# A change to a kernel

A Trainium2 kernel in Tile for eight cores. Each change is traced through the code before it is run; then its result is given, and at the end why.

## The inputs

From the reference program:

~~~python
kernel_name = 'mk_adj_resnorm_d4_adj_r2_e2d566'
~~~

The reference program's inputs, by name, type and shape, before any split over the cores:

~~~text
x: bfloat16 [4096, 128]
adj: bfloat16 [4096, 4096]
L0_gnn_W_in: bfloat16 [128, 128]
L0_gnn_W_out: bfloat16 [128, 128]
L1_gnn_t: bfloat16 [1]
L1_gnn_alpha: bfloat16 [1]
L1_gnn_W: bfloat16 [128, 128]
L1_gnn_b: bfloat16 [128]
L2_gnn_W0: bfloat16 [3, 128, 128]
L2_gnn_b0: bfloat16 [128]
L2_gnn_W1: bfloat16 [3, 128, 128]
L2_gnn_b1: bfloat16 [128]
L3_gnn_beta1: bfloat16 [1]
L3_gnn_beta2: bfloat16 [1]
~~~

## The kernel

This version passes the check below.

~~~python
import heapq
from concourse import mybir
import concourse.bass as bass
from concourse.masks import make_identity
F32 = mybir.dt.float32
BF = mybir.dt.bfloat16
OP = mybir.AluOpType
ACT = mybir.ActivationFunctionType
AX = mybir.AxisListType
NC = 8
N = 4096
R = N // NC
H = 128
NT = R // 128
EPS = 1e-5
SHIFT = 20.0
BETA_MAX = 18.0
PIECE = 0.53
LAND = 1.8
def input_shard_spec():
    return {"adj": (("core_a", "core_b", "hbm"), None)}
def kernel(tc, ins, outs):
    nc = tc.nc
    with tc.sbuf_pool(name="persist", bufs=1) as sb, tc.sbuf_pool(name="work", bufs=4) as wk, \
            tc.psum_pool(name="psum", bufs=1) as ps:
        _body(tc, nc, ins, outs, sb, wk, ps)
class Line:
    def __init__(self):
        self.now, self.n, self.heap, self.free = 0.0, 0, [], {}
    def push(self, gen, at, rank=1, want=None, n=None):
        if n is None:
            self.n += 1
            n = self.n
        heapq.heappush(self.heap, (at, rank, n, gen, want))
    def add(self, gen, after=0.0):
        self.push(gen, self.now + after)
    def run(self):
        while self.heap:
            self.now, rank, n, gen, want = heapq.heappop(self.heap)
            if want:
                free = self.free.get(want[0], 0.0)
                if free > self.now + 1e-6:
                    self.push(gen, free, rank, want, n)
                    continue
                self.free[want[0]] = self.now + want[1]
            try:
                step = next(gen)
            except StopIteration:
                continue
            if isinstance(step, tuple):
                self.push(gen, self.now, step[2], step[:2])
            else:
                self.push(gen, self.now + step)
def on(engine, hop):
    def run(us, issue, wait=True, rank=0):
        yield (engine, us, rank)
        issue()
        if wait:
            yield us + hop
    return run
V, S, T, G = on("V", 0.14), on("S", 0.16), on("T", 0.17), on("G", 0.22)
def _body(tc, nc, ins, outs, sb, wk, ps):
    ps2 = tc.psum_pool(name="psum_small", bufs=1)
    psq = ps2.__enter__()
    adj, x = ins["adj"], ins["x"]
    ve, ac, pe, gp = nc.vector, nc.scalar, nc.tensor, nc.gpsimd
    def acc(name, dt=F32, w=512):
        return ps.tile([128, w], dt, name=name, tag="acc", bufs=4)
    def pq_(name, dt=F32, w=512):
        return psq.tile([128, w], dt, name=name, tag="pq", bufs=3)
    def tp_(name, dt=BF, w=512):
        return psq.tile([128, w], dt, name=name, tag="tp", bufs=1)
    A2 = [sb.tile([128, 2, NT, R], BF, name=f"A{q}") for q in range(NT)]
    A = [A2[c // 2][:, c % 2] for c in range(NC)]
    AT = sb.tile([128, NT, NC, R], BF, name="AT")
    X0 = sb.tile([128, NC, NT, H], BF, name="X0")
    xo = sb.tile([128, NT, H], BF, name="xo")
    ident = sb.tile([128, 128], BF, name="ident")
    make_identity(nc, ident[:])
    for c in range(NC):
        if c == 1:
            pid = nc.sync.partition_id()
            nc.sync.dma_start(out=xo[:], in_=x[bass.ds(pid * R, R), :].rearrange("(p t) f -> p t f", t=NT))
        if c == 0:
            for u in range(0, NT, 2):
                nc.sync.dma_start(out=A[0][:, u:u + 2, :],
                                  in_=adj[:, 0:R].rearrange("(p t) j -> p t j", t=NT)[:, u:u + 2, :])
            continue
        if c == NC - 2:
            nc.sync.dma_start(out=X0[:], in_=x.rearrange("(c p t) f -> p c t f", c=NC, t=NT))
        nc.sync.dma_start(out=A[c],
                          in_=adj[:, c * R:(c + 1) * R].rearrange("(p t) j -> p t j", t=NT))
    def wload(name, ap):
        w = sb.tile([128, H], BF, name=name)
        nc.sync.dma_start(out=w[:], in_=ap)
        return w
    Win = wload("Win", ins["L0_gnn_W_in"][:, :])
    Wout = wload("Wout", ins["L0_gnn_W_out"][:, :])
    W1n = wload("W1n", ins["L1_gnn_W"][:, :])
    sc = sb.tile([128, 3], BF, name="sc")
    for i, nm in enumerate(["L1_gnn_alpha", "L3_gnn_beta1", "L3_gnn_beta2"]):
        nc.sync.dma_start(out=sc[:, i:i + 1], in_=ins[nm][:].unsqueeze(0).to_broadcast([128, 1]))
    b1bc = wload("b1bc", ins["L1_gnn_b"][:].unsqueeze(0).to_broadcast([128, H]))
    Wc = [[wload(f"Wc{l}{k}", ins[f"L2_gnn_W{l}"][k, :, :]) for k in range(3)] for l in range(2)]
    cb = []
    for l in range(2):
        t = sb.tile([128, H], BF, name=f"cb{l}")
        gp.memset(t[:], 0.0)
        nc.sync.dma_start(out=t[0:1, :], in_=ins[f"L2_gnn_b{l}"][:].unsqueeze(0))
        cb.append(t)
    ones = sb.tile([128, 128], BF, name="ones")
    gp.memset(ones[:], 1.0)
    mhalf = sb.tile([128, 2], F32, name="mhalf")
    gp.memset(mhalf[:], -0.5)
    def gbuf(name):
        return [sb.tile([128, NC, 258], BF, name=f"{name}{q}") for q in range(NT)]
    ga, gb_, gc = (gbuf(n) for n in ("ga", "gb", "gc"))
    G1, G2, GT, GH, GT2 = ([g[:, :, 0:H] for g in l] for l in (ga, gb_, gc, ga, gb_))
    GA = [[g[:] for g in l] for l in (gc, ga)]
    FO = [g[:, :, 0:2 * H].rearrange("p c (t f) -> p c t f", t=2) for g in gb_[:2]]
    PA = sb.tile([128, NC, R + 8], BF, name="PA")
    RA = sb.tile([128, NC, R + 8], BF, name="RA")
    nsem = 1 + 4 * 10
    with tc.collective(replica_groups=[list(range(NC))],
                       shared_outs=[g[:] for g in ga + gb_ + gc + [RA]], sems=nsem) as cc:
        semi = iter(cc.sems)
        link = [cc, semi]
        line = Line()
        arrive = {}
        def send(dst, src, key=None):
            if key is not None:
                arrive[key] = line.now + LAND
            cc, semi = link
            s = next(semi)
            inc = cc.remote_dma_broadcast_einops(dst, src, remote_sem=s, repeat="R p f -> S p R f")
            cc.wait_inc(s, inc, acquire=[dst])
        rs = sb.tile([128, NT, NC], F32, name="rs")
        with tc.manual_schedule(engines={mybir.EngineType.PE, mybir.EngineType.DVE, mybir.EngineType.Activation}):
            warm = acc("warm")
            for _ in range(16):
                pe.matmul(warm[:, 0:128], lhsT=ident[:], rhs=ident[:], start=True, stop=True)
            yps = {}
            def l0_mm(it, c):
                if it not in yps:
                    yps[it] = acc(f"yp{it}")
                for q in range(NT):
                    pe.matmul(yps[it][:, 0:128], lhsT=X0[:, c, q, :], rhs=AT[:, q, c, it * 128:(it + 1) * 128],
                              start=(q, c) == (0, 0), stop=(q, c) == (NT - 1, NC - 1))
            for c in range(NC):
                if c == NC - 1:
                    for k in range(NC - 1):
                        l0_mm(0, k)
                pts = [(tp_ if t == 3 else pq_)(f"pt{c}_{t}", BF) for t in range(NT)]
                if c == 0:
                    for t in range(NT):
                        for it in range(2):
                            pe.transpose(pts[t][:, it * 128:(it + 1) * 128], A[c][:, it, t:R:NT], ident[:])
                for t in range(NT):
                    pt = pts[t]
                    for it in range(2 if c == 0 else 0, NT):
                        pe.transpose(pt[:, it * 128:(it + 1) * 128], A[c][:, it, t:R:NT], ident[:])
                    csl = PA[:, c, R + 2 * t:R + 2 * t + 2].bitcast(F32)
                    if t % 2:
                        ac.activation(AT[:, t, c, :], pt[:], ACT.Copy, accum_out=csl)
                    else:
                        ve.tensor_scalar(AT[:, t, c, :], pt[:], 1.0, None, op0=OP.mult, op1=OP.add, accum_out=csl)
                pp = acc(f"pp{c}")
                for it in range(NT):
                    pe.matmul(pp[:], lhsT=xo[:, it, :], rhs=A[c][:, it, :], start=it == 0, stop=it == NT - 1)
                ac.activation(PA[:, c, 0:R], pp[:], ACT.Copy)
                for t in range(NT):
                    junk = wk.tile([128, R], BF, name="junk", bufs=2)
                    ve.tensor_scalar(junk[:], A[c][:, t, :], 1.0, None, op0=OP.mult, op1=OP.add,
                                     accum_out=rs[:, t, c:c + 1])
        s = next(semi)
        inc = cc.remote_dma_broadcast_einops(RA[:], PA[:], remote_sem=s, rearrange="R p S f -> S p R f")
        cc.wait_inc(s, inc, acquire=[RA[:]])
        scf = sb.tile([128, 3], F32, name="scf")
        ve.tensor_copy(out=scf[:], in_=sc[:])
        alpha = scf[:, 0:1]
        om_alpha = sb.tile([128, 1], F32, name="om_alpha")
        ve.tensor_scalar(om_alpha[:], alpha, -1.0, 1.0, op0=OP.mult, op1=OP.add)
        deg = sb.tile([128, NT], F32, name="deg")
        ve.tensor_reduce(deg[:], rs[:], axis=AX.X, op=OP.add)
        def guarded_recip(dst, d, cmp, tag):
            z = wk.tile([128, NT], F32, name=f"z{tag}")
            ve.tensor_scalar(z[:], d, 0.0, None, op0=cmp)
            u = wk.tile([128, NT], F32, name=f"u{tag}")
            if cmp == OP.is_le:
                ve.scalar_tensor_tensor(u[:], d, 0.0, z[:], op0=OP.max, op1=OP.add)
            else:
                ve.tensor_tensor(u[:], d, z[:], op=OP.add)
            ve.reciprocal(dst, u[:])
            return z
        rrow = sb.tile([128, NT], F32, name="rrow")
        guarded_recip(rrow[:], deg[:], OP.is_le, "r")
        inv1 = sb.tile([128, NT], F32, name="inv1")
        od = sb.tile([128, NT], F32, name="od")
        ve.tensor_scalar(od[:], deg[:], alpha, om_alpha[:], op0=OP.mult, op1=OP.add)
        z1 = guarded_recip(inv1[:], od[:], OP.is_equal, "o")
        ve.tensor_scalar(z1[:], z1[:], -1.0, 1.0, op0=OP.mult, op1=OP.add)
        ve.tensor_tensor(inv1[:], inv1[:], z1[:], op=OP.mult)
        cdeg = sb.tile([128, NT], F32, name="cdeg")
        ve.tensor_reduce(cdeg[:], RA[:, :, R:R + 8].bitcast(F32).rearrange("p r t -> p t r"), axis=AX.X, op=OP.add)
        rcol = sb.tile([128, NT], F32, name="rcol")
        guarded_recip(rcol[:], cdeg[:], OP.is_le, "c")
        def ln_stats(v, mv):
            st = wk.tile([128, 6], F32, name="st")
            yield from V(0.2, lambda: ve.bn_stats(st[:], v))
            yield from V(0.08, lambda: ve.bn_aggr(mv, st[:]))
        def layernorm(v, dst):
            mv = wk.tile([128, 2], F32, name="mv")
            yield from ln_stats(v, mv[:])
            va = wk.tile([128, 1], F32, name="va")
            yield from V(0.07, lambda: ve.tensor_scalar(va[:], mv[:, 1:2], EPS, None, op0=OP.add))
            rstd = wk.tile([128, 1], F32, name="rstd")
            yield from G(0.51, lambda: gp.tensor_tensor(rstd[:], va[:], mhalf[:, 0:1], op=OP.pow))
            yield from V(0.26, lambda: ve.tensor_scalar(dst, v, mv[:, 0:1], rstd[:], op0=OP.subtract, op1=OP.mult))
        def transposed(dst, src, scale=None):
            p = tp_("tp", BF, 128)[:, 0:128]
            yield from T(0.07, lambda: pe.transpose(p, src, ident[:]))
            kw = {} if scale is None else {"scale": scale}
            yield from S(0.2, lambda: ac.activation(dst, p, ACT.Copy, **kw))
        X1 = sb.tile([128, NT, H], BF, name="X1")
        X1T = sb.tile([128, NT, 128], BF, name="X1T")
        W1T = sb.tile([128, H], BF, name="W1T")
        def l0_main():
            line.add(transposed(W1T[:], W1n[:]))
            for it in range(NT):
                for c in range(NC - 1 if it == 0 else 0, NC):
                    yield from T(PIECE / 2, lambda: l0_mm(it, c), False, 1)
                line.add(l0_tail(it, yps[it]), PIECE / 2 + 0.17)
            yield from main()
        def l0_tail(it, yp):
            yT = wk.tile([128, 128], BF, name="yT")
            yield from S(0.25, lambda: ac.activation(yT[:], yp[:, 0:128], ACT.Copy))
            p1 = pq_("p1")
            yield from T(0.07, lambda: pe.matmul(p1[:, 0:128], lhsT=yT[:], rhs=Win[:], start=True, stop=True))
            v = wk.tile([128, H], F32, name="v0")
            yield from V(0.26, lambda: ve.scalar_tensor_tensor(v[:], p1[:, 0:128], rrow[:, it:it + 1], xo[:, it, :],
                                                               op0=OP.mult, op1=OP.add), False)
            while line.now < 4.0:
                yield 0.1
            p2 = pq_("p2")
            def out_side():
                for r in range(NC):
                    pe.matmul(p2[:, 0:128], lhsT=RA[:, r, it:R:NT], rhs=Wout[:], start=r == 0, stop=r == NC - 1)
            yield from T(0.55, out_side)
            v2 = wk.tile([128, H], F32, name="v2")
            yield from V(0.26, lambda: ve.scalar_tensor_tensor(v2[:], p2[:, 0:128], rcol[:, it:it + 1], v[:],
                                                               op0=OP.mult, op1=OP.add))
            yield from layernorm(v2[:], X1[:, it, :])
            send(G1[it], X1[:, it, :], ("G1", it))
            yield from transposed(X1T[:, it, :], X1[:, it, :], om_alpha[:])
        def prod(G, key, tag, feat_major, emit, pre=None):
            p = [acc(f"{tag}{it}") for it in range(NT)]
            todo = {it: list(range(NT)) for it in range(NT)}
            pq = {}
            while todo:
                pick = [(it, q) for it in todo for q in todo[it] if line.now >= arrive.get((key, q), 1e9)]
                if not pick:
                    yield 0.05
                    continue
                it, q = pick[0]
                first, last = len(todo[it]) == NT, len(todo[it]) == 1
                todo[it].remove(q)
                if last and pre:
                    pq[it] = pq_("pq")[:, 0:128]
                    yield from T(0.14, lambda: pre(it, pq[it]), False, 1)
                def some(cs):
                    for c in cs:
                        a = AT[:, q, c, it * 128:(it + 1) * 128]
                        g = G[q][:, c, :]
                        pe.matmul(p[it][:, 0:128], lhsT=g if feat_major else a, rhs=a if feat_major else g,
                                  start=first and c == 0, stop=last and c == NC - 1)
                for c in range(0, NC, 4):
                    yield from T(PIECE / 2, lambda: some(range(c, c + 4)), False, 1)
                if last:
                    del todo[it]
                    line.add(emit(it, p[it], pq.get(it)), PIECE / 2 + 0.17)
                else:
                    yield PIECE / 2 - 0.1
        X2 = sb.tile([128, NT, H], BF, name="X2")
        X2T = sb.tile([128, NT, 128], BF, name="X2T")
        def pre1(it, pq):
            pe.matmul(pq, lhsT=X1T[:, it, :], rhs=W1T[:], start=True, stop=False)
        def emit1(it, p, pq):
            y = wk.tile([128, 128], BF, name="y1")
            yield from S(0.25, lambda: ac.activation(y[:], p[:, 0:128], ACT.Copy, scale=alpha))
            yield from T(0.07, lambda: pe.matmul(pq, lhsT=y[:], rhs=W1T[:], start=False, stop=True))
            v = wk.tile([128, H], F32, name="v0")
            yield from V(0.26, lambda: ve.scalar_tensor_tensor(v[:], pq, inv1[:, it:it + 1], b1bc[:],
                                                               op0=OP.mult, op1=OP.add))
            v2 = wk.tile([128, H], F32, name="v2")
            yield from V(0.2, lambda: ve.scalar_tensor_tensor(v2[:], v[:], 0.0, X1[:, it, :], op0=OP.max, op1=OP.add))
            yield from layernorm(v2[:], X2[:, it, :])
            send(G2[it], X2[:, it, :], ("G2", it))
            yield from transposed(X2T[:, it, :], X2[:, it, :])
        Hh = sb.tile([128, NT, H], BF, name="Hh")
        HhT = sb.tile([128, NT, 128], BF, name="HhT")
        def cheb(l, Gin, kin, Gt, kt, xT, tail):
            T1 = sb.tile([128, NT, H], BF, name=f"T1_{l}")
            T1T = sb.tile([128, NT, 128], BF, name=f"T1T_{l}")
            def emit_a(it, p, _):
                yield from V(0.26, lambda: ve.tensor_copy(out=T1[:, it, :], in_=p[:, 0:128]))
                send(Gt[it], T1[:, it, :], (kt, it))
                yield from transposed(T1T[:, it, :], T1[:, it, :])
            def pre_b(it, pq):
                pe.matmul(pq, lhsT=ones[:], rhs=cb[l][:], start=True, stop=False)
                pe.matmul(pq, lhsT=xT[:, it, :], rhs=Wc[l][0][:], start=False, stop=False)
                pe.matmul(pq, lhsT=T1T[:, it, :], rhs=Wc[l][1][:], start=False, stop=False)
            def emit_b(it, p, pq):
                t2 = wk.tile([128, 128], BF, name="t2")
                yield from V(0.26, lambda: ve.scalar_tensor_tensor(t2[:], p[:, 0:128], 2.0, xT[:, it, :],
                                                                   op0=OP.mult, op1=OP.subtract))
                yield from T(0.07, lambda: pe.matmul(pq, lhsT=t2[:], rhs=Wc[l][2][:], start=False, stop=True))
                line.add(elu_exp(pq, e := wk.tile([128, H], F32, name="ee")))
                yield from tail(it, pq, e, p)
            def elu_exp(pq, e):
                m = wk.tile([128, H], F32, name="em")
                yield from S(0.25, lambda: ac.activation(m[:], pq, ACT.Relu, scale=-1.0), False)
                reads.append(pq)
                yield 0.4
                yield from S(0.2, lambda: ac.activation(e[:], m[:], ACT.Exp, scale=-1.0), False)
            yield from prod(Gin, kin, f"ca{l}_", False, emit_a)
            yield from prod(Gt, kt, f"cb{l}_", True, emit_b, pre_b)
        def tail_h(it, pq, e, p):
            r = wk.tile([128, H], F32, name="er")
            yield from V(0.26, lambda: ve.tensor_scalar(r[:], pq, 0.0, -1.0, op0=OP.max, op1=OP.add))
            yield 0.22
            yield from V(0.25, lambda: ve.tensor_tensor(Hh[:, it, :], e[:], r[:], op=OP.add))
            send(GH[it], Hh[:, it, :], ("GH", it))
            yield from transposed(HhT[:, it, :], Hh[:, it, :])
        XN = [sb.tile([128, NT, 258], BF, name=f"XN{l}") for l in range(2)]
        XB = [sb.tile([128, NT, 128], BF, name=f"XB{l}") for l in range(2)]
        epsrow = sb.tile([128, 2], F32, name="epsrow")
        gp.memset(epsrow[:, 0:1], 0.0)
        gp.memset(epsrow[:, 1:2], EPS)
        bh = sb.tile([128, 1], F32, name="bh")
        ve.tensor_scalar(bh[:], scf[:, 1:2], float(H) ** -0.5, None, op0=OP.mult)
        for l in range(2):
            gp.memset(XN[l][:, :, 256:258], 1.0)
        mine = {}
        reads = []
        def attn_send(l, it, xn, bank):
            p = bank[:, 256:320].bitcast(BF)
            yield from T(0.07, lambda: pe.transpose(p, xn, ident[:]))
            if l == 0:
                yield from S(0.2, lambda: ac.activation(XN[l][:, it, 0:128], p, ACT.Copy, scale=float(H) ** -0.5), False)
            else:
                yield from V(0.2, lambda: ve.tensor_copy(out=XN[l][:, it, 0:128], in_=p))
            if l == 0:
                yield from S(0.2, lambda: ac.activation(XB[l][:, it, :], p, ACT.Copy, scale=bh[:]), False)
            else:
                yield from V(0.17, lambda: ve.tensor_scalar(XB[l][:, it, :], XN[l][:, it, 0:128], scf[:, 2:3], None,
                                                            op0=OP.mult), False)
            send(GA[l][it][:, :, 0:128], XN[l][:, it, 0:128], (f"GA{l}", it))
            mine[l, it] = line.now + 0.3
        def tail_x3(it, pq, e, p):
            r = wk.tile([128, H], F32, name="er")
            yield from V(0.26, lambda: ve.scalar_tensor_tensor(r[:], pq, 0.0, X2[:, it, :], op0=OP.max, op1=OP.add), False)
            reads.append(pq)
            yield 0.62
            v = wk.tile([128, H], F32, name="v2")
            yield from V(0.2, lambda: ve.tensor_tensor(v[:], r[:], e[:], op=OP.add))
            mv = wk.tile([128, 2], F32, name="mv")
            yield from ln_stats(v[:], mv[:])
            ab = wk.tile([128, 2], F32, name="ab")
            yield from V(0.07, lambda: ve.scalar_tensor_tensor(ab[:], mv[:, 1:2].to_broadcast([128, 2]),
                                                               1e-24 * EPS / H, epsrow[:], op0=OP.max, op1=OP.add))
            rs2 = wk.tile([128, 2], F32, name="rs2")
            yield from G(0.51, lambda: gp.tensor_tensor(rs2[:, 0:1], ab[:, 0:1], mhalf[:, 0:1], op=OP.pow))
            line.add(x3_norm(it, v, mv, ab, rs2))
            xn = wk.tile([128, H], BF, name="xn")
            yield from V(0.26, lambda: ve.tensor_scalar(xn[:], v[:], mv[:, 0:1], rs2[:, 0:1], op0=OP.subtract,
                                                        op1=OP.mult))
            yield from attn_send(0, it, xn[:], p)
        def x3_norm(it, v, mv, ab, rs2):
            yield from G(0.51, lambda: gp.tensor_tensor(rs2[:, 1:2], ab[:, 1:2], mhalf[:, 0:1], op=OP.pow))
            yield from V(0.26, lambda: ve.tensor_scalar(XN[0][:, it, 128:256], v[:], mv[:, 0:1], rs2[:, 1:2],
                                                        op0=OP.subtract, op1=OP.mult))
            send(GA[0][it][:, :, 128:258], XN[0][:, it, 128:258], ("GV0", it))
        def masks():
            for g in range(NC):
                q, c = g // 2, 4 * (g % 2)
                for u in range(0, 4, 2):
                    yield from V(0.35, lambda: ve.tensor_scalar(
                        A[g][:, u:u + 2, :], AT[:, q, c + u:c + u + 2, :], 0.0, 1e-30, op0=OP.is_gt, op1=OP.max),
                        False, 2)
                    yield 1.1
        def main():
            yield from prod(G1, "G1", "a1_", True, emit1, pre1)
            line.add(masks(), 2.0)
            yield from cheb(0, G2, "G2", GT, "T1", X2T, tail_h)
            yield from cheb(1, GH, "GH", GT2, "T2", HhT, tail_x3)
            yield from attn((tail_a, tail_b))
        X4 = sb.tile([128, NT, H], BF, name="X4")
        scores = {}
        def score_bank():
            if not scores:
                ps2.__exit__(None, None, None)
                scores["ctx"] = tc.psum_pool(name="psum_scores", bufs=1, reuse_waits="tile")
                scores["pool"] = scores["ctx"].__enter__()
            return scores["pool"]
        def attn(tails):
            po, Ps, done = {}, {}, {}
            todo = [(l, it, q) for l in range(2) for it in range(NT) for q in range(NT)]
            total, groups = len(todo), []
            count = {}
            def score(s_, cs, l, it, q):
                for c in cs:
                    pe.matmul(s_[:, c, :], lhsT=GA[l][q][:, c, 0:128], rhs=XB[l][:, it, :], start=True, stop=True)
                return s_
            def soft(n, s_):
                l, it, q = groups[n]
                e = wk.tile([128, NC, 128], BF, name="e", bufs=3)
                P = wk.tile([128, NC, 128], BF, name="P", bufs=4)
                parts = 2 if n >= total - 2 else 1
                for u in range(parts):
                    k = slice(NC // parts * u, NC // parts * (u + 1))
                    yield from S(0.905 if parts == 1 else 0.48, lambda: ac.activation(
                        e[:, k, :], s_[:, k, :], ACT.Exp, bias=-SHIFT), False, 1)
                    if u == parts - 1:
                        done[n] = line.now + 0.95 / parts
                    yield 1.05 if parts == 1 else 0.63
                    b = slice(u, u + 1) if parts == 2 else slice(0, 2)
                    four = [t[:].rearrange("p (b k) i -> p b k i", b=2)[:, b] for t in (P, e)]
                    yield from V(0.61 / parts, lambda: ve.tensor_tensor(
                        four[0], four[1], A2[q][:, b, :, 128 * it:128 * (it + 1)], op=OP.min), u == parts - 1)
                Ps[n] = P
            def pv(n, cs):
                l, it, q = groups[n]
                k = count[l, it] = count.get((l, it), 0) + (0 in cs)
                if k == 1 and 0 in cs:
                    po[l, it] = acc(f"po{l}_{it}")
                for c in cs:
                    pe.matmul(po[l, it][:, 0:129], lhsT=Ps[n][:, c, :], rhs=GA[l][q][:, c, 128:257],
                              start=k == 1 and c == 0, stop=k == NT and c == NC - 1)
            def may_score(l, it, q):
                if len(reads) < 3 * NT:
                    return False
                n = len(groups) - 2
                need = [mine.get((l, it), 1e9), arrive.get((f"GA{l}", q), 1e9), done.get(n, 1e9) if n >= 0 else 0.0]
                return line.now >= max(need)
            nv = 0
            while nv < total:
                n = len(groups)
                ready = [g for g in todo if may_score(*g)] if n - nv < 4 else []
                if ready:
                    todo.remove(ready[0])
                    groups.append(ready[0])
                    s_ = score_bank().tile([128, NC, 128], F32, name="s", tag="s", bufs=2)
                    for c in range(0, NC, 4):
                        yield from T(PIECE / 2, lambda: score(s_, range(c, c + 4), *ready[0]), False, 1)
                    line.add(soft(n, s_), PIECE / 2 + 0.17)
                elif nv in Ps:
                    for c in range(0, NC, 4):
                        yield from T(PIECE / 2, lambda: pv(nv, range(c, c + 4)), False, 1)
                    l, it, q = groups[nv]
                    nv += 1
                    if count[l, it] == NT:
                        line.add(tails[l](it, po[l, it]), PIECE / 2 + 0.17)
                else:
                    yield 0.05
        def tail_a(it, p):
            rz = wk.tile([128, 1], F32, name="rz")
            yield from V(0.07, lambda: ve.reciprocal(rz[:], p[:, 128:129]))
            z = wk.tile([128, H], F32, name="ya")
            yield from V(0.2, lambda: ve.tensor_scalar(z[:], p[:, 0:128], rz[:], None, op0=OP.mult))
            y = XN[1][:, it, 128:256]
            yield from V(0.2, lambda: ve.scalar_tensor_tensor(y, z[:], 0.3, z[:], op0=OP.mult, op1=OP.max))
            sq = wk.tile([128, H], F32, name="sq")
            ss = wk.tile([128, 2], F32, name="ss")
            yield from V(0.26, lambda: ve.scalar_tensor_tensor(sq[:], y, 1.0, y, op0=OP.mult, op1=OP.mult,
                                                               accum_out=ss[:, 0:1]), False)
            send(GA[1][it][:, :, 128:258], XN[1][:, it, 128:258], ("GV1", it))
            yield 0.4
            yield from V(0.07, lambda: ve.tensor_scalar(ss[:, 1:2], ss[:, 0:1], 1e-24, None, op0=OP.max))
            rn = wk.tile([128, 1], F32, name="rn")
            yield from G(0.51, lambda: gp.tensor_tensor(rn[:], ss[:, 1:2], mhalf[:, 0:1], op=OP.pow))
            xn = wk.tile([128, H], BF, name="xn")
            yield from V(0.17, lambda: ve.tensor_scalar(xn[:], y, rn[:], None, op0=OP.mult))
            yield from attn_send(1, it, xn[:], p)
        def tail_b(it, p):
            rz = wk.tile([128, 1], F32, name="rz")
            yield from V(0.07, lambda: ve.reciprocal(rz[:], p[:, 128:129]), False)
            y = wk.tile([128, H], F32, name="ya")
            z = wk.tile([128, H], F32, name="yz")
            yield from S(0.25, lambda: ac.activation(z[:], p[:, 0:128], ACT.Relu, scale=0.7))
            yield from V(0.26, lambda: ve.scalar_tensor_tensor(y[:], p[:, 0:128], 0.3, z[:], op0=OP.mult, op1=OP.add))
            v2 = wk.tile([128, H], F32, name="v2")
            yield from V(0.2, lambda: ve.scalar_tensor_tensor(v2[:], y[:], rz[:], XN[0][:, it, 128:256],
                                                              op0=OP.mult, op1=OP.add))
            yield from layernorm(v2[:], X4[:, it, :])
            h, u = divmod(it, 2)
            send(FO[h][:, :, u, :], X4[:, it, :])
            if u == 1:
                nc.sync.dma_start(
                    out=outs[0].rearrange("(c p t) f -> p c t f", c=NC, t=NT)[:, :, 2 * h:2 * h + 2, :], in_=FO[h])
        E = mybir.EngineType
        with tc.manual_schedule(engines={E.PE, E.DVE, E.Activation, E.Pool}):
            line.add(l0_main())
            line.run()
        pss, ps3 = scores["pool"], scores["ctx"]
        big = sb.tile([1, 2], F32, name="big")
        ve.tensor_scalar(big[:], scf[0:1, 1:3], -1.0, None, op0=OP.mult)
        ve.tensor_tensor(big[:], big[:], scf[0:1, 1:3], op=OP.max)
        ve.tensor_tensor(big[:, 0:1], big[:, 0:1], big[:, 1:2], op=OP.max)
        flag = sb.tile([1, 1], mybir.dt.int32, name="flag")
        ve.tensor_scalar(flag[:], big[:, 0:1], BETA_MAX, None, op0=OP.is_gt)
    def row_max_attn(l, tail):
        S = AT[:, 0:2].rearrange("p q c i -> p (q c i)").bitcast(F32)
        P = X0[:].rearrange("p c t f -> p (c t f)")
        for it in range(NT):
            for g in range(NC):
                q, c = g // 2, 4 * (g % 2)
                s_ = acc("rs")
                pe.matmul(s_[:], lhsT=XN[l][:, it, 0:128], rhs=GA[l][q][:, c:c + 4, 0:128], start=True, stop=True)
                mt = pss.tile([128, 4, 128], BF, name="mt", tag="s", bufs=2)
                for k in range(4):
                    pe.transpose(mt[:, k, :], A[g][:, k, it * 128:(it + 1) * 128], ident[:])
                sg = S[:, g * R:(g + 1) * R]
                m = wk.tile([128, R], F32, name="P", bufs=4)
                ve.tensor_scalar(m[:], mt[:].rearrange("p k i -> p (k i)"), 0.5, None, op0=OP.is_gt)
                ve.scalar_tensor_tensor(sg, s_[:], scf[:, 1 + l:2 + l], m[:], op0=OP.mult, op1=OP.mult)
                ve.tensor_scalar(m[:], m[:], 1e9, -1e9, op0=OP.mult, op1=OP.add)
                ve.tensor_tensor(sg, sg, m[:], op=OP.add)
            nmx = wk.tile([128, 1], F32, name="ss")
            ve.tensor_reduce(nmx[:], S, axis=AX.X, op=OP.max)
            ve.tensor_scalar(nmx[:], nmx[:], -1.0, None, op0=OP.mult)
            ac.activation(P, S, ACT.Exp, bias=nmx[:])
            po = acc("rpo")
            for g in range(NC):
                q, c = g // 2, 4 * (g % 2)
                pt = pss.tile([128, R], BF, name="rpt", tag="s", bufs=2)
                for k in range(4):
                    j = g * R + k * 128
                    pe.transpose(pt[:, k * 128:(k + 1) * 128], P[:, j:j + 128], ident[:])
                ve.tensor_copy(out=PA[:, g, 0:R], in_=pt[:])
                for k in range(4):
                    pe.matmul(po[:, 0:129], lhsT=PA[:, g, k * 128:(k + 1) * 128], rhs=GA[l][q][:, c + k, 128:257],
                              start=g == 0 and k == 0, stop=g == 7 and k == 3)
            for _ in tail(it, po):
                pass
    redo = nc.values_load(flag[0:1, 0:1], min_val=0, max_val=1)
    with tc.If(redo > 0):
        with tc.collective(replica_groups=[list(range(NC))], shared_outs=[g[:] for g in ga + gb_[:2]], sems=12) as cc2:
            link[:] = [cc2, iter(cc2.sems)]
            row_max_attn(0, tail_a)
            row_max_attn(1, tail_b)
    ps3.__exit__(None, None, None)
~~~

## The check

Each version is built for the chip and then run in the instruction-level simulator with its race detector on. The run must end, and the outputs must be finite and agree with the reference within bounds. A version can fail by a data race, a semaphore race, a deadlock, NaN or inf, wrong values, a read of memory that it has not written, or a refusal by the build. The simulator fills memory that was never written with NaN and refuses most reads of bytes that still belong to an earlier tile. Tile gives a tile its slot at its first write; tiles of one tag take their slots in the order in which the code first writes them, while other ready work may be reordered; a deadlock over slots is found when the kernel is built. The race detector takes semaphore waits and drains, with what follows from them, as order. Queue order serves between TensorE's matmuls and transposes, except in the row-tile case below; on another engine it does not order a compute instruction's write after an earlier compute instruction's read, whatever the distance. It also counts as data races, when nothing orders them, two engines on one PSUM bank and 32-partition quadrant, reads included; two matmuls from different row tiles of one tiling mode into one bank and quadrant; and two Pool instructions in which different Q7 cores both read or both write the same 16 partitions, the cores being counted from each operand's start partition. A wait on an engine's compute instruction covers its earlier compute instructions. Most reads of SBUF or PSUM bytes last written under another tensor's name are refused, padding included.

## Change 1, to the kernel above

~~~diff
--- before.py
+++ after.py
@@ -204,18 +204,21 @@
         ve.tensor_reduce(cdeg[:], RA[:, :, R:R + 8].bitcast(F32).rearrange("p r t -> p t r"), axis=AX.X, op=OP.add)
         rcol = sb.tile([128, NT], F32, name="rcol")
         guarded_recip(rcol[:], cdeg[:], OP.is_le, "c")
-        def ln_stats(v, mv):
+        def ln_stats(v, mv, rank=0):
             st = wk.tile([128, 6], F32, name="st")
-            yield from V(0.2, lambda: ve.bn_stats(st[:], v))
-            yield from V(0.08, lambda: ve.bn_aggr(mv, st[:]))
-        def layernorm(v, dst):
+            yield from V(0.2, lambda: ve.bn_stats(st[:], v), True, rank)
+            yield from V(0.08, lambda: ve.bn_aggr(mv, st[:]), True, rank)
+        def layernorm(v, dst, rank=0):
             mv = wk.tile([128, 2], F32, name="mv")
-            yield from ln_stats(v, mv[:])
+            yield from ln_stats(v, mv[:], rank)
             va = wk.tile([128, 1], F32, name="va")
-            yield from V(0.07, lambda: ve.tensor_scalar(va[:], mv[:, 1:2], EPS, None, op0=OP.add))
+            yield from V(0.07, lambda: ve.tensor_scalar(va[:], mv[:, 1:2], EPS, None, op0=OP.add), True, rank)
             rstd = wk.tile([128, 1], F32, name="rstd")
             yield from G(0.51, lambda: gp.tensor_tensor(rstd[:], va[:], mhalf[:, 0:1], op=OP.pow))
-            yield from V(0.26, lambda: ve.tensor_scalar(dst, v, mv[:, 0:1], rstd[:], op0=OP.subtract, op1=OP.mult))
+            if rank:
+                yield from G(0.77, lambda: gp.tensor_scalar(dst, v, mv[:, 0:1], rstd[:], op0=OP.subtract, op1=OP.mult))
+            else:
+                yield from V(0.26, lambda: ve.tensor_scalar(dst, v, mv[:, 0:1], rstd[:], op0=OP.subtract, op1=OP.mult))
         def transposed(dst, src, scale=None):
             p = tp_("tp", BF, 128)[:, 0:128]
             yield from T(0.07, lambda: pe.transpose(p, src, ident[:]))
@@ -255,7 +258,6 @@
         def prod(G, key, tag, feat_major, emit, pre=None):
             p = [acc(f"{tag}{it}") for it in range(NT)]
             todo = {it: list(range(NT)) for it in range(NT)}
-            pq = {}
             while todo:
                 pick = [(it, q) for it in todo for q in todo[it] if line.now >= arrive.get((key, q), 1e9)]
                 if not pick:
@@ -264,9 +266,6 @@
                 it, q = pick[0]
                 first, last = len(todo[it]) == NT, len(todo[it]) == 1
                 todo[it].remove(q)
-                if last and pre:
-                    pq[it] = pq_("pq")[:, 0:128]
-                    yield from T(0.14, lambda: pre(it, pq[it]), False, 1)
                 def some(cs):
                     for c in cs:
                         a = AT[:, q, c, it * 128:(it + 1) * 128]
@@ -277,7 +276,9 @@
                     yield from T(PIECE / 2, lambda: some(range(c, c + 4)), False, 1)
                 if last:
                     del todo[it]
-                    line.add(emit(it, p[it], pq.get(it)), PIECE / 2 + 0.17)
+                    line.add(emit(it, p[it], p[it][:, 128:256]), PIECE / 2 + 0.17)
+                    if pre:
+                        yield from T(0.14, lambda: pre(it, p[it][:, 128:256]), False, 0)
                 else:
                     yield PIECE / 2 - 0.1
         X2 = sb.tile([128, NT, H], BF, name="X2")
@@ -298,6 +299,7 @@
             yield from transposed(X2T[:, it, :], X2[:, it, :])
         Hh = sb.tile([128, NT, H], BF, name="Hh")
         HhT = sb.tile([128, NT, 128], BF, name="HhT")
+        turned = []
         def cheb(l, Gin, kin, Gt, kt, xT, tail):
             T1 = sb.tile([128, NT, H], BF, name=f"T1_{l}")
             T1T = sb.tile([128, NT, 128], BF, name=f"T1T_{l}")
@@ -305,6 +307,7 @@
                 yield from V(0.26, lambda: ve.tensor_copy(out=T1[:, it, :], in_=p[:, 0:128]))
                 send(Gt[it], T1[:, it, :], (kt, it))
                 yield from transposed(T1T[:, it, :], T1[:, it, :])
+                turned.append(it)
             def pre_b(it, pq):
                 pe.matmul(pq, lhsT=ones[:], rhs=cb[l][:], start=True, stop=False)
                 pe.matmul(pq, lhsT=xT[:, it, :], rhs=Wc[l][0][:], start=False, stop=False)
@@ -319,7 +322,6 @@
             def elu_exp(pq, e):
                 m = wk.tile([128, H], F32, name="em")
                 yield from S(0.25, lambda: ac.activation(m[:], pq, ACT.Relu, scale=-1.0), False)
-                reads.append(pq)
                 yield 0.4
                 yield from S(0.2, lambda: ac.activation(e[:], m[:], ACT.Exp, scale=-1.0), False)
             yield from prod(Gin, kin, f"ca{l}_", False, emit_a)
@@ -341,7 +343,6 @@
         for l in range(2):
             gp.memset(XN[l][:, :, 256:258], 1.0)
         mine = {}
-        reads = []
         def attn_send(l, it, xn, bank):
             p = bank[:, 256:320].bitcast(BF)
             yield from T(0.07, lambda: pe.transpose(p, xn, ident[:]))
@@ -359,7 +360,6 @@
         def tail_x3(it, pq, e, p):
             r = wk.tile([128, H], F32, name="er")
             yield from V(0.26, lambda: ve.scalar_tensor_tensor(r[:], pq, 0.0, X2[:, it, :], op0=OP.max, op1=OP.add), False)
-            reads.append(pq)
             yield 0.62
             v = wk.tile([128, H], F32, name="v2")
             yield from V(0.2, lambda: ve.tensor_tensor(v[:], r[:], e[:], op=OP.add))
@@ -437,7 +437,7 @@
                     pe.matmul(po[l, it][:, 0:129], lhsT=Ps[n][:, c, :], rhs=GA[l][q][:, c, 128:257],
                               start=k == 1 and c == 0, stop=k == NT and c == NC - 1)
             def may_score(l, it, q):
-                if len(reads) < 3 * NT:
+                if len(turned) < 2 * NT:
                     return False
                 n = len(groups) - 2
                 need = [mine.get((l, it), 1e9), arrive.get((f"GA{l}", q), 1e9), done.get(n, 1e9) if n >= 0 else 0.0]
@@ -486,12 +486,14 @@
             yield from V(0.07, lambda: ve.reciprocal(rz[:], p[:, 128:129]), False)
             y = wk.tile([128, H], F32, name="ya")
             z = wk.tile([128, H], F32, name="yz")
+            v2 = wk.tile([128, H], F32, name="v2")
+            rank = 0 if it == NT - 1 else 2
             yield from S(0.25, lambda: ac.activation(z[:], p[:, 0:128], ACT.Relu, scale=0.7))
-            yield from V(0.26, lambda: ve.scalar_tensor_tensor(y[:], p[:, 0:128], 0.3, z[:], op0=OP.mult, op1=OP.add))
-            v2 = wk.tile([128, H], F32, name="v2")
+            yield from V(0.26, lambda: ve.scalar_tensor_tensor(y[:], p[:, 0:128], 0.3, z[:], op0=OP.mult, op1=OP.add),
+                         True, rank)
             yield from V(0.2, lambda: ve.scalar_tensor_tensor(v2[:], y[:], rz[:], XN[0][:, it, 128:256],
-                                                              op0=OP.mult, op1=OP.add))
-            yield from layernorm(v2[:], X4[:, it, :])
+                                                              op0=OP.mult, op1=OP.add), True, rank)
+            yield from layernorm(v2[:], X4[:, it, :], rank)
             h, u = divmod(it, 2)
             send(FO[h][:, :, u, :], X4[:, it, :])
             if u == 1:
~~~

### Trace

1. Hunks in order.
 - `ln_stats` and `layernorm` gain `rank`; with a rank, the final normalise moves from DVE to Pool (SBUF `v`, `mv`, `rstd`, `dst`).
 - `prod` drops the `pq_("pq")` tile. The side product now lives in `p[it][:, 128:256]` (tag "acc", 4 slots), and `pre` is issued after the last main matmul.
 - `turned` replaces `reads`; `may_score` needs 8 entries instead of 12.
 - `tail_b` gets rank 2 for `it` 0 to 2, and its `v2` tile() call moves up.

2. Layout of the shared bank. An acc tile is [128, 512] F32, one bank of 2048 B. Main product: columns 0-127. Side product: 128-255. `attn_send` takes `bank[:, 256:320].bitcast(BF)`, 64 words holding 128 BF. The three ranges are disjoint. `emit` gets `p[it][:, 128:256]`, an AP as before, while `p[it]` stays a tile for `attn_send`.

3. Does the `start=True` in `pre1` or `pre_b` damage the main sum? The Trainium skill's PSUM page says it clears the has_written bits of the whole bank in the written quadrants, not the data. The last `some` piece, with c=7 and `stop=last`, is issued before `pre` on the in-order PE, so no main matmul follows the clear. Columns 0-127 keep their values for the `activation` in `emit1` or for `t2`. The score code writes four `start=True` outputs per bank and reads them all later, on the same data-not-cleared rule.

4. Could the `start=False, stop=True` matmul of `emit` be issued before `pre`? Take the last piece popped at time t. T is free at t+0.265; `line.add(emit, ...)` is due at t+0.435; `pre` asks for T at t with rank 0 and is pushed at that moment. The emit's own T request comes after S (0.25+0.16) or V (0.26+0.14), near t+0.83, with a larger n. A rank tie goes to the smaller n, so `pre` is first. In `pre_b` the order is ones/cb, xT, T1T, then t2 from emit: one start, three accumulates. No other start enters that bank until `attn_send`, after the pq reads are issued.

5. Operands of the later `pre`: X1T[it], T1T[it] and xT[it] are written by `transposed` right after each send, while the last q arrives 1.8 after its send. `transposed` takes about 0.6, so the writers are traced before, for it=3 too.

6. Bank conflicts. PE (`pre`) may now meet ACT or DVE reading columns 0-127 of the same bank, and the Relu on ACT meets the `r` read on DVE. All of these name one tile, and the automatic dependencies serialise same-bank pairs of two engines. All PE outputs are 128 rows with K=128, so there are no differing row tiles.

7. Slots of "acc": does a new tile's first write on PE stand before an old tile's last PE write? That would be a deadlock if no other of the four slots could come free.
 - a1 to ca0: `emit1(3)` starts about 2.0 after `emit1(0)` and its last pq read is near 3.05. G2,0 arrives near 5.
 - cb0 to ca1: `emit_b(0)` sends at about 1.65, so GH,0 arrives near 3.45. `emit_b(3)` starts near 2.0 and issues its PE write near 2.4. ca1_0 needs one slot at 3.45, ca1_3 a fourth near 5.
 - cb1 to po: po[0, it] follows a score that needs `mine[0, it]`, set after both reads in `attn_send`. The k-th po therefore finds k finished cb1 tiles.
 No cycle.

8. Is `ps2.__exit__` now too early? Its remaining users are pts, p1, p2 and `tp_` in `transposed`. The last `tp_` users are T1T of l=1. `turned.append(it)` stands after their ACT copy, so 8 entries mean all are issued. HhT and X2T precede, since ca1 needs GH,3, which lands 1.8 after its send. Later tails use `bank`, not `tp_`. The score tiles, two of 2 banks, take the same four banks, and their waits come from `reuse_waits="tile"`. No `reads` name survives in the printed code.

9. Pool `tensor_scalar`: all operands are in SBUF, fp32 in and BF out, with two F32 [128,1] scalars and start partition 0, so core k keeps its own 16 partitions. `rstd` comes from the previous Pool instruction and `mv` from DVE; both are tracked tiles. Pool never touches PSUM here. The signature `run(us, issue, wait=True, rank=0)` accepts `True, rank`.

10. `v2` is declared earlier, but its slot comes at first write. At most four tails hold v2, mv, st, va and rstd, with four slots each; the tail_x3 holders finished long before GA1,3 arrived.

11. Can `tail_b(3)`, rank 0, overtake `tail_b(2)`, rank 2? With `if u == 1` the output DMA of FO[1] is issued at it=3, so the send of it=2 must be issued before. Unloaded chain: it=3 about 3.05; it=2 about 3.64. If the two started only 0.5 apart, the DMA would read a stale half.

12. Start gap. GA1,3 lands about 8 after the last l=0 score, by which time the nine groups with it, q in 0-2 are mostly issued. What remains, in `todo` order, is (1,0,3), (1,1,3), (1,2,3), (1,3,0) to (1,3,3). At about 0.95 per group, tail 3 starts some 3 to 4 after tail 2. Against that, Pool carries 1.28 per tail for tails 0-2 at a spacing near 0.95, adding at most about 0.8. On DVE, the 0.61 `min` ops delay the rank-2 steps (0.81 per tail) by perhaps 1 to 1.5.

13. Even with that delay, tail 2's two Pool steps should be requested before tail 3's `pow`, and tail 3 then queues behind them. For tails 0 and 1 the ranks are equal, the steps the same, and the earlier one leads. The order holds, by estimate rather than by a guard.

14. Weighing. Bank sharing, accumulation order, slot order and pool exit all close. The riskiest new access is the FO[1] output DMA against the send of it=2. It is closed only by the group order in `todo = [(l, it, q) ...]`, which leaves it=3's groups for the end. Should it slip, stale bytes would be read. The forecast is a pass.

Verdict before the run: it passes the check (chance of passing: 75 in 100).

### Result

The version read memory that it had not written, or went out of bounds.

~~~text
concourse.bass_interp.WorkerFailure: Worker process crashed during simulation: 4 (exit code 1), 5 (exit code 1)
Worker 4 raised RuntimeError: Attempt to read data for sbuf tensor ee_1815 (id: 210) accessed memory that's potentially conflicting with
- ee_1423 (line 320, id: 177)
(The other worker
~~~

## Trying a fix

The message says that a read of `ee_1815` met bytes still held by `ee_1423`, a tile created on line 320, the `ee` call in `emit_b`. A tag with four slots serves eight such tiles, so `ee_1815` is likely one of l=1, read before its `ACT.Exp` was issued. The early products leave a backlog, so `emit_b(3)` comes nearly 6 after `emit_b(0)`. GA0,0 arrives about 5.7 after `emit_b(0)`. The line `len(turned) < 2 * NT` then admits a score at once, and `soft` can take ACT for 0.905 just before that Exp. The Exp slips by more than the 0.22 that separates it from the read in `tail_x3`. The old `reads` gate prevented this. A repair must order each read after its Exp; waiting there keeps early scores. `tail_h` has the same timed read, and FO[1]'s DMA the same timed order.

~~~diff
--- before.py
+++ after.py
@@ -300,5 +300,5 @@
         Hh = sb.tile([128, NT, H], BF, name="Hh")
         HhT = sb.tile([128, NT, 128], BF, name="HhT")
-        turned = []
+        turned, made, sent = [], [], []
         def cheb(l, Gin, kin, Gt, kt, xT, tail):
             T1 = sb.tile([128, NT, H], BF, name=f"T1_{l}")
@@ -325,4 +325,5 @@
                 yield 0.4
                 yield from S(0.2, lambda: ac.activation(e[:], m[:], ACT.Exp, scale=-1.0), False)
+                made.append(e)
             yield from prod(Gin, kin, f"ca{l}_", False, emit_a)
             yield from prod(Gt, kt, f"cb{l}_", True, emit_b, pre_b)
@@ -331,4 +332,6 @@
             yield from V(0.26, lambda: ve.tensor_scalar(r[:], pq, 0.0, -1.0, op0=OP.max, op1=OP.add))
             yield 0.22
+            while all(t is not e for t in made):
+                yield 0.05
             yield from V(0.25, lambda: ve.tensor_tensor(Hh[:, it, :], e[:], r[:], op=OP.add))
             send(GH[it], Hh[:, it, :], ("GH", it))
@@ -362,4 +365,6 @@
             yield from V(0.26, lambda: ve.scalar_tensor_tensor(r[:], pq, 0.0, X2[:, it, :], op0=OP.max, op1=OP.add), False)
             yield 0.62
+            while all(t is not e for t in made):
+                yield 0.05
             v = wk.tile([128, H], F32, name="v2")
             yield from V(0.2, lambda: ve.tensor_tensor(v[:], r[:], e[:], op=OP.add))
@@ -497,4 +502,7 @@
             h, u = divmod(it, 2)
             send(FO[h][:, :, u, :], X4[:, it, :])
+            sent.append(it)
+            while u == 1 and it - 1 not in sent:
+                yield 0.05
             if u == 1:
                 nc.sync.dma_start(
~~~

Each `e` enters `made` only after its Exp is issued, so both tails read it afterwards, whatever ACT is doing. The Relu precedes that Exp, so the bank's later `po` follows it too. The DMA of each output half now follows both sends. In the redo arm the even send is already listed, so no loop spins. The new risk is a shifted order among ACT, DVE and slots once scores overlap the last tail; no cycle is visible. Chance of passing: 82 in 100.

The patched version passed the check.

The run confirms that with the waits on `made` no refused read remains; the patched version was not run on a chip. The patch cures the fault and keeps the early scores. It gives up only the fixed spacing where a wait binds. The `sent` guard and the `tail_h` wait were not tested alone. Another timed order remains: `pv` reads the columns sent under `"GV0"`, a key that `may_score` does not consult.

## Why change 1 failed

Tile orders a read after a write only if the write was issued earlier in the code's order. The generators settle that order by simulated time while the kernel is built. `yield 0.62` in `tail_x3` was a timed assumption about another generator, not a dependency.

Before the change, `len(reads) < 3 * NT` protected it: no score, and so no `soft`, could be issued until all Relus and the `r` reads were. A first `soft` then asked for ACT at least 0.7 later, 0.265 between the two score pieces and the 0.435 delay after the second, while the Exp was due 0.4 after its Relu.

The code settles the chip: in the failing program the read precedes its producer, so DVE would use stale bytes.

The trace in hindsight. Step 8 failed. It asked of `reads` only whether `ps2.__exit__` came too early, and closed with "No `reads` name survives in the printed code". Step 6 met the Relu and the `r` read but looked only at banks. No step visited `e`, `yield 0.62` or the Exp; following S after the new gate, with 0.62 against 0.4, would have shown a slack of only 0.22. Step 7's spacing of about 2.0 between the first and last `emit_b` also left out the backlog of products, and so hid that the last tail meets the first score.

Steps 11 to 13 spent the same kind of doubt on FO[1] and closed it by estimate. The patched version guards that order with `sent`, but no run shows that the guard was needed. Step 14 then called this DMA the riskiest new access, while the read that failed was that of `e`. Step 4's order of `pre` before the emit's matmul recounts correctly.

To carry over. When a gate in a generator-timed issue order is loosened, list every producer and consumer pair kept in order only by fixed delays, and recount each with the newly admitted work occupying the producer's engine.
